# A change to a kernel

A Trainium2 kernel in raw Bass. Each change is traced through the code before it is run; then its result is given, and at the end why.

## The inputs

From the reference program:

~~~python
kernel_name = 'mk_prb_d1_jaxref_r8_c9dc63'
_drawn_inputs = setup_inputs
def setup_inputs(seed: int=0):
    np.random.seed(seed)
    _w = jnp.asarray
    def _L0_attn_setup():
        import jax, jax.numpy as jnp
        import numpy as np
        HEADS = 16
        SCALE = 8.0
        EPS = 1e-12
        def _l2norm(t):
            n = jnp.sqrt(jnp.sum(t * t, axis=-1, keepdims=True))
            return t / jnp.maximum(n, EPS)
        key = jax.random.key(seed)
        k0, k1, k2, k3, k4 = jax.random.split(key, 5)
        b, n, d = (1, 512, 128)
        w_scale = 1.0 / np.sqrt(d)
        return {'x': jax.random.normal(k0, (b, n, d), dtype=jnp.float32), 'Wq': jax.random.normal(k1, (d, d), dtype=jnp.float32) * w_scale, 'Wk': jax.random.normal(k2, (d, d), dtype=jnp.float32) * w_scale, 'Wv': jax.random.normal(k3, (d, d), dtype=jnp.float32) * w_scale, 'Wo': jax.random.normal(k4, (d, d), dtype=jnp.float32) * w_scale}
    _L0_attn_in = _L0_attn_setup()
    def _L0_ffn_setup():
        import jax, jax.numpy as jnp
        import numpy as np
        B, S, H, M, E, K = (4, 256, 128, 512, 8, 2)
        key = jax.random.key(seed)
        ks = jax.random.split(key, 6)
        x = jax.random.normal(ks[0], (B, S, H), dtype=jnp.float32)
        Wr = jax.random.normal(ks[1], (E, H), dtype=jnp.float32) * (1.0 / np.sqrt(H))
        W1 = jax.random.normal(ks[2], (E, M, H), dtype=jnp.float32) * np.sqrt(2.0 / (H + M))
        b1 = jax.random.normal(ks[3], (E, M), dtype=jnp.float32) * 1e-06
        W2 = jax.random.normal(ks[4], (E, H, M), dtype=jnp.float32) * np.sqrt(2.0 / (H + M))
        b2 = jax.random.normal(ks[5], (E, H), dtype=jnp.float32) * 1e-06
        return {'x': x, 'Wr': Wr, 'W1': W1, 'b1': b1, 'W2': W2, 'b2': b2}
    _L0_ffn_in = _L0_ffn_setup()
    _d = {'L0_attn_x': _L0_attn_in['x'], 'L0_attn_Wq': _L0_attn_in['Wq'], 'L0_attn_Wk': _L0_attn_in['Wk'], 'L0_attn_Wv': _L0_attn_in['Wv'], 'L0_attn_Wo': _L0_attn_in['Wo'], 'L0_ffn_Wr': _L0_ffn_in['Wr'], 'L0_ffn_W1': _L0_ffn_in['W1'], 'L0_ffn_b1': _L0_ffn_in['b1'], 'L0_ffn_W2': _L0_ffn_in['W2'], 'L0_ffn_b2': _L0_ffn_in['b2']}
    _x0 = _d['L0_attn_x']
    _d['L0_attn_x'] = jax.random.normal(jax.random.fold_in(jax.random.key(seed), 1), (16, 512, 128), dtype=_x0.dtype)
    del _x0
    return _d
def setup_inputs(seed=0):
    import zlib
    import numpy as np
    out = dict(_drawn_inputs(seed))
    spreads = {}
    factors = {}
    for name, (base, spread) in spreads.items():
        noise = np.random.default_rng([zlib.crc32(name.encode()), seed]).standard_normal(out[name].shape)
        drawn = base * np.exp(spread * noise) if base else spread * noise
        out[name] = jnp.asarray(drawn.astype(out[name].dtype))
    for name, factor in factors.items():
        out[name] = (out[name] * factor).astype(out[name].dtype)
    return out
~~~

## The kernel

This version passes the check below. Parts that the changes do not touch are left out, as marked.

~~~python
from contextlib import ExitStack
import concourse.bass as bass
from concourse import mybir
P = 128
ALU = mybir.AluOpType
ACT = mybir.ActivationFunctionType
AX = mybir.AxisListType
F32 = mybir.dt.float32
F16 = mybir.dt.float16
I32 = mybir.dt.int32
U16 = mybir.dt.uint16
def build(nc, x, Wq, Wk, Wv, Wo, Wr, W1, b1, W2_, b2, out):
    NB, N, D = x.shape
    E, M, _ = W1.shape
    H, DH = 16, D // 16
    TB = N // P
    T = NB * TB
    QH, NQ = 4, H // 4
    MC = M // P
    TOPK = 2
    FJ = 2
    FT = FJ * P
    FSH = FT.bit_length() - 1
    FFN_TILES = (TOPK * NB * N + E * (FT - 1)) // FT
    SLOTS = FFN_TILES * FT
    HALF = NB // 2
    EARLY = (TOPK * HALF * N - E * (FT - 1) + FT - 1) // FT
    COVER = (TOPK * HALF * N + E * (FT - 1)) // FT
    RETURN0 = COVER + 2
    BACK0 = RETURN0 + 4
    MOVES = TB * TOPK
    MORE = MOVES + 1
    SENT = MOVES + MORE * (HALF - 1)
    LEAD = 4
    SCALE, NORM_EPS, LN_EPS = 8.0, 1e-12, 1e-5
    UP = 64.0
    NQK = 2 * H
    WV0, WEND = E + 2 * D, E + 3 * D
    B1C, W2C, B2C = M, M + MC, 2 * M + MC
    WX = B2C + D
    ST = 4 * TB
    SELECT = 11
    UN = 5
    UW = 1024
    PARTS = [(0, 0, P, P, N - P), (0, 0, 0, 0, P), (1, 1, P, P, N - P), (3, 1, 0, 3 * P, P), (2, 4, 0, 2 * P, 2 * P)]
    KEPT = [0, 2, 1, 3, 4]
    VW = 2 * DH + 2
    with ExitStack() as ctx:
        def sb(name, shape, dt=F32):
            return ctx.enter_context(nc.sbuf_tensor(name, shape, dt))
        def sem(name):
            return ctx.enter_context(nc.semaphore(name))
        def sems(names):
            return [sem(n) for n in names.split()]
        def pair(name):
            return [sem(f"{name}{s}") for s in range(2)]
        def dram(name, shape, dt=F32):
            return nc.dram_tensor(name, shape, dt).ap()
        xn_rows = dram("xn_rows", [NB, N, 2 * D], U16)
        xn_cols = dram("xn_cols", [NB, D, N])
        slot_x = dram("slot_x", [SLOTS + E * FT, 2 * D], U16)
        slot_y = dram("slot_y", [SLOTS, D])
        identf = sb("identf", [P, P])
        identh = sb("identh", [P, P], F16)
        before = sb("before", [P, P], F16)
        ones = sb("ones", [P, P], F16)
        causal = sb("causal", [P, P])
        zeros = sb("zeros", [P, D])
        back = sb("back", [P, E])
        consti = sb("consti", [P, E + 1], I32)
        residue = sb("residue", [P, E], F16)
        wall = sb("wall", [P, WEND])
        wo = sb("wo", [P, D])
        wexp = sb("wexp", [P, E, WX])
        b1n = sb("b1n", [E * MC, P])
        acc = sb("acc", [P, T, D])
        xs = sb("xs", [P, 2, 2, TB, D])
        bst = sb("bst", [P, 2, TB, 6])
        mv = sb("mv", [P, 2, TB, 2])
        std = sb("std", [P, 2, TB])
        rstd = sb("rstd", [P, 2, TB])
        xns = sb("xns", [P, 2, TB, D])
        xts = sb("xts", [P, 2, 2, N])
# ... lines 84 to 93 left out
        whole = xns[:].bitcast(U16).rearrange("p s t (d x) -> p s t x d", x=2)
# ... lines 95 to 97 left out
        mark = sb("mark", [P, ST, E])
# ... lines 99 to 102 left out
        cnt = sb("cnt", [P, 5, 3, 2 * E])
        cnti = sb("cnti", [P, 3, E], I32)
        counts = sb("counts", [P, 2, E])
        upto = sb("upto", [P, 4, E])
        ends = sb("ends", [P, 3, E])
        begins = sb("begins", [P, 3, E])
        jumps = sb("jumps", [P, 2, E])
        tile_at = sb("tile_at", [P, 1])
        weight = sb("weight", [P, 3 * E])
        past = sb("past", [P, 3 * E])
        expert = sb("expert", [P, 1])
        pick = sb("pick", [P, P], F16)
        slots = sb("slots", [P, T, TOPK], I32)
        gate = sb("gate", [P, TOPK, T])
        tile_i = sb("tile_i", [P, FFN_TILES], I32)
        lastf = sb("lastf", [P, 4, E])
        last_i = sb("last_i", [P, E], I32)
        xt = sb("xt", [P, N])
        rnb = sb("rnb", [P, TB, NQK])
        qn = sb("qn", [P, NQK, DH])
        dup = sb("dup", [P, TB, 2, H, 4 * DH], F16)
        qks = sb("qks", [P, 2, 2, NQ, N], F16)
        v = sb("v", [P, 2, TB * H, VW])
# ... lines 126 to 148 left out
        psum = ctx.enter_context(nc.psum_tensor("psum", [P, 8, 512], F32))
        score = [psum[:, 2 * s:2 * s + 2, :].rearrange("p a b -> p (a b)") for s in range(2)]
        ps_o, ps_out, ps_pc = psum[:, 4, :], psum[:, 6, :], psum[:, 7, :]
        ps_octet = [ps_o, ps_pc]
        ps_proj = [psum[:, 5 + (t in (1, 2)), :] for t in range(TB)]
        ps_last = [ps_out, psum[:, 5, :]]
        ps_pick = psum[:, 5, 3 * D:3 * D + FFN_TILES]
        made, zero_made = sems("made zero_made")
        w_in, wv_in, acc_in, b1_in, b2_in, wn_in = sems("w_in wv_in acc_in b1_in b2_in wn_in")
        rows_out = pair("rows_out")
        xs_in, cols_out = [pair("xs_in0"), pair("xs_in1")], [pair("cols_out0"), pair("cols_out1")]
        stats, mv_ready, std_ready, rstd_ready, xn_ready, split_done = sems("stats mv_ready std_ready rstd_ready xn_ready split_done")
        tr_done, xts_ready, joint_done, sq_ready, ss_ready = sems("tr_done xts_ready joint_done sq_ready ss_ready")
        norms_ready, zeroed, padded, halves, sel, selected = sems("norms_ready zeroed padded halves sel selected")
        wtr_done, wt_ready, btr_done, bt_ready = sems("wtr_done wt_ready btr_done bt_ready")
        r_step, counted, totals_read, placed = sems("r_step counted totals_read placed")
        ends_ready, last_step, lasts_ready, routed = sems("ends_ready last_step lasts_ready routed")
        residue_ready, later_ready = sems("residue_ready later_ready")
        gap_exp, = sems("gap_exp")
        pick_ready, picked, plan_ready = sems("pick_ready picked plan_ready")
        xt_in, proj_done, rn_done, qn_done, proj_evac = sems("xt_in proj_done rn_done qn_done proj_evac")
        hi_done, dup_done = sems("hi_done dup_done")
        qk_turned = [sem(f"qk_turned{t}") for t in range(TB)]
# ... lines 172 to 179 left out
        def some(count):
            return not isinstance(count, int) or count > 0
        def counted_by(eng, count):
            return count if isinstance(count, int) else eng.to_reg(count)
        def known(i, value):
            return isinstance(i, int) and i == value
        def at(i, n=1):
            return slice(i, i + n) if isinstance(i, int) else bass.ds(i, n)
        def batch_rows(t, b):
            return t.rearrange("b (t p) d -> p (b t) d", p=P)[:, at(TB * b, TB), :]
        def batch_cols(b):
            return xn_cols.rearrange("b d n -> d b n")[:, at(b), :].rearrange("d b n -> d (b n)")
        def tile_rows(t, k):
            return t.rearrange("(u p) d -> p u d", p=P)[:, at(FJ * k, FJ), :]
        def stage_a(eng, step):
            for i in range(4):
                step(i, i % 2, i // 2)
            with eng.Fori(2, NB // 4 - 1) as j:
                step(2 * j, 0, j)
                step(2 * j + 1, 1, j)
            for i in range(NB // 2 - 2, NB // 2):
                step(i, i % 2, i // 2)
# ... lines 202 to 217 left out
        def expert_tiles(eng, step):
            for k in range(4):
                step(k, k % 2)
            with eng.Fori(2, FFN_TILES // 2 - 1) as i:
                step(2 * i, 0)
                step(2 * i + 1, 1)
            for k in range(2 * (FFN_TILES // 2 - 1), FFN_TILES):
                step(k, k % 2)
        @block.sync
        def _(sp):
            def load_x(i, par):
                for s in range(2):
                    if some(2 * i + s - 3):
                        sp.wait_ge(xn_ready, 2 * i + s - 3)
                    sp.dma_start(xs[:, par, s], batch_rows(x, 2 * i + s)).then_inc(xs_in[par][s], 16)
            def load_weights(i):
                if some(2 * i):
                    sp.wait_ge(wtr_done, 2 * i)
                w1_e = W1.rearrange("e (c m) d -> m (e c) d", m=P)[:, at(MC * i, MC), :]
                sp.dma_start(w1n, w1_e).then_inc(wn_in, 16)
                w2_e = W2_.rearrange("e d m -> d e m")[:, at(i), :].rearrange("d e m -> d (e m)")
                sp.dma_start(w2n, w2_e).then_inc(wn_in, 16)
            def store(i, par):
                for s in range(2):
                    sp.wait_ge(split_done, 2 * i + s + 1)
                    sp.dma_start(batch_rows(xn_rows, 2 * i + s), split[:, s].rearrange("p t x d -> p t (x d)")).then_inc(rows_out[s], 16)
                for s in range(2):
                    sp.wait_ge(xts_ready, 2 * i + s + 1)
                    sp.dma_start(batch_cols(2 * i + s), xts[:, par, s]).then_inc(cols_out[par][s], 16)
            def step(i, par, j):
                if not known(i, 0):
                    store(i - 1, 1 - par)
                load_weights(i)
                if not (known(i, NB // 2 - 2) or known(i, NB // 2 - 1)):
                    load_x(i + 2, par)
# ... lines 253 to 259 left out
            def load_xt(b):
                if some(TB * b):
                    sp.wait_ge(proj_done, TB * b)
                sp.dma_start(xt[:], batch_cols(b)).then_inc(xt_in, 16)
            sp.wait_ge(cols_out[0][0], 16 * (NB // 4))
            load_xt(0)
            store(NB // 2 - 1, 1)
            sp.dma_start(b1n[:], b1.rearrange("e (c m) -> (e c) m", m=P)).then_inc(b1_in, 16)
            b2_all = b2.rearrange("e d -> (e d)").rearrange("(a e d) -> a e d", a=1, e=E).broadcast_to([P, E, D])
            sp.dma_start(wexp[:, :, B2C:WX], b2_all).then_inc(b2_in, 16)
            sp.wait_ge(zero_made, 1)
            for k in range(2 * QH):
                r = 32 * (k % QH) + 2 * DH * (k // QH)
                sp.dma_start(wo[r:r + 2 * DH, :], Wo[2 * DH * k:2 * DH * (k + 1), :]).then_inc(wo_in, 16)
            spare = slot_x.rearrange("(u p) d -> p u d", p=P)[:, TOPK * T:SLOTS // P, :]
            nothing = zeros[:].bitcast(U16).rearrange("p (a d) -> p a d", a=1).broadcast_to([P, SLOTS // P - TOPK * T, 2 * D])
            sp.dma_start(spare, nothing).then_inc(zeroed, 16)
            for s in range(2):
                for par in range(2):
                    sp.wait_ge(cols_out[par][s], 16 * (NB // 4))
                sp.wait_ge(rows_out[s], 16 * (NB // 2))
            def load_rows(m, j):
                if some(8 * MOVES * (m - j)):
                    sp.wait_ge(moved[j], 8 * MOVES * (m - j))
                sp.dma_start(halves_of_rows[:, j, 0], batch_rows(xn_rows, m)).then_inc(rows_in[j], 16)
            sp.wait_ge(norms_ready, NB)
            load_rows(0, 0)
            load_rows(1, 1)
            load_xt(1)
            def turn_qk(b, t, par):
                tiles, units = counted_by(sp, TB * b + t + 1), counted_by(sp, UN * NQ * (b - 1))
                sp.wait_ge(made, 1)
                sp.wait_ge(dup_done, tiles)
                if some(b - 1):
                    sp.wait_ge(scored, units)
                sp.wait_ge(made, 1)
                to = qks[:, par].rearrange("p s q n -> p (s q) n")[:, :, t * P:(t + 1) * P]
                sp.dma_start_transpose(to, dup[:, t].rearrange("p s h c -> p (s h c)")).then_inc(qk_turned[t], 16)
            for t in range(TB):
                turn_qk(0, t, 0)
            sp.wait_ge(zeroed, 16)
            sp.wait_ge(lasts_ready, 1)
            for e in range(E):
                k = sp.value_load(last_i[0:1, e:e + 1], min_val=0, max_val=FFN_TILES + E - 1)
                nothing = zeros[:].bitcast(U16).rearrange("p (a d) -> p a d", a=1).broadcast_to([P, FJ, 2 * D])
                sp.dma_start(tile_rows(slot_x, k), nothing).then_inc(padded, 16)
            def load_acc(first, tiles):
                acc_rows = x.rearrange("b (t p) d -> p (b t) d", p=P)
                sp.dma_start(acc[:, first:first + tiles, :], acc_rows[:, first:first + tiles, :]).then_inc(acc_in, 16)
            load_acc(0, T // 2)
            def store_out(m):
                sp.wait_ge(added, m + 1)
                sp.dma_start(batch_rows(out, m), acc[:, at(TB * m, TB), :]).then_inc(stored, 16)
            rows_at = {(1, 1): 2, (2, 1): 3, (3, 1): 4, (4, 1): 5, (5, 0): 6, (5, 3): 7, (6, 3): 8, (7, 3): 9}
            def rows_due(b, t):
                if (b, t) in rows_at:
                    load_rows(rows_at[b, t], rows_at[b, t] % 2)
            def load_tile(k, s):
                if some(k - 1):
                    sp.wait_ge(xgt_ready, k - 1)
                sp.dma_start_transpose(xg[:, s], slot_x[FT * k:FT * (k + 1), :] if isinstance(k, int)
                                       else slot_x[bass.ds(FT * k, FT), :]).then_inc(xg_in[s], 16)
            def first_tiles():
                for j in range(2):
                    sp.wait_ge(moved[j], 8 * MOVES * HALF)
                for k in range(2):
                    load_tile(k, k)
# ... lines 327 to 345 left out
            def store_tile(k, s):
                sp.wait_ge(ys_ready, k + 1)
                sp.dma_start(tile_rows(slot_y, k), ys[:, s]).then_inc(y_out[s], 16)
# ... lines 349 to 377 left out
            for h in range(2):
                sp.wait_ge(added, NB + h)
                first = TB * (NB - 1) + TB // 2 * h
                half = batch_rows(out, NB - 1)[:, TB // 2 * h:TB // 2 * (h + 1), :]
                sp.dma_start(half, acc[:, first:first + TB // 2, :]).then_inc(stored, 16)
            sp.wait_ge(stored, 16 * (NB + 1))
        @block.gpsimd
        def _(pool):
            pool.memset(zeros[:], 0.0).then_inc(zero_made, 1)
            pool.memset(identf[:], 1.0)
            pool.memset(identh[:], 1.0)
            pool.memset(before[:], 1.0)
            pool.memset(causal[:], 1.0)
            pool.memset(v[:], 0.0)
            pool.iota(consti[:, 0:E], pattern=[[-1, E]], base=E, channel_multiplier=0)
            pool.iota(consti[:, E:], pattern=[[1, 1]], base=0, channel_multiplier=FT)
            pool.memset(upto[:], 0.0)
            pool.memset(weight[:], 1.0)
            pool.memset(ones[:], 1.0).then_inc(made, 1)
            pool.wait_ge(made, 1)
            for m in (identf, identh):
                pool.affine_select(out=m[:], in_=m[:], compare_op=ALU.is_equal, fill=0.0, base=0,
                                   pattern=[[-1, P]], channel_multiplier=1)
            pool.affine_select(out=before[:], in_=before[:], compare_op=ALU.is_gt, fill=0.0, base=0,
                               pattern=[[1, P]], channel_multiplier=-1)
            pool.affine_select(out=causal[:], in_=causal[:], compare_op=ALU.is_ge, fill=0.0, base=0,
                               pattern=[[1, P]], channel_multiplier=-1).then_inc(made, 1)
            pool.tensor_copy(back[:], consti[:, 0:E])
            pool.tensor_copy(tile_at[:], consti[:, E:])
            pool.memset(weight[:, E - 1:E], 1.0 - E)
            pool.memset(weight[:, 2 * E - 1:2 * E], 1.0 - E)
            pool.memset(weight[:, 3 * E - 1:3 * E], 0.0)
            pool.memset(v[:, :, :, DH:DH + 1], 1.0)
            pool.memset(cnt[:], 0.0).then_inc(made, 1)
            pool.wait_ge(residue_ready, 2)
            pool.wait_ge(xn_ready, 2)
            for c in range(T * E // P):
                same = residue[:].rearrange("p (a e) -> p a e", a=1).broadcast_to([P, T, E])
                ins = pool.affine_select(out=later[:, c], in_=same, compare_op=ALU.is_gt, fill=0.0, base=-P * c,
                                         pattern=[[E, T], [1, E]], channel_multiplier=-1)
            ins.then_inc(later_ready, 1)
            def sum_squares(i, par):
                if not (known(i, NB // 2 - 2) or known(i, NB // 2 - 1)):
                    count = counted_by(pool, 2 * i + 6)
                    pool.wait_ge(xn_ready, count)
                for s in range(2):
                    b = 2 * i + s
                    src = sq[:, par, s].rearrange("p t (h d) -> p t h d", d=DH)
                    count = counted_by(pool, TB * (b + 1))
                    pool.wait_ge(made, 1)
                    pool.wait_ge(sq_ready, count)
                    if some(b):
                        count = counted_by(pool, b)
                        pool.wait_ge(ss_ready, count)
                    pool.tensor_tensor(half_sums, src[:, :, :, 0:4], src[:, :, :, 4:8], ALU.add).then_inc(halves, 1)
                    pool.wait_ge(halves, 2 * b + 1)
                    pool.tensor_tensor(quarter_sums, half_sums[:, :, :, 0:2], half_sums[:, :, :, 2:4], ALU.add)\
                        .then_inc(halves, 1)
                    pool.wait_ge(halves, 2 * b + 2)
                    if some(b - 1):
                        pool.wait_ge(norms_ready, b - 1)
                    pool.tensor_tensor(sums[:, s], quarter_sums[:, :, :, 0], quarter_sums[:, :, :, 1], ALU.add)\
                        .then_inc(ss_ready, 1)
            def step(i, par, j):
                if not known(i, 0):
                    sum_squares(i - 1, 1 - par)
            stage_a(pool, step)
            sum_squares(NB // 2 - 1, 1)
            steps = 0
            def stepped(ins):
                nonlocal steps
                steps += 1
                ins.then_inc(last_step, 1)
                pool.wait_ge(last_step, steps)
            pool.wait_ge(ends_ready, 1)
            sizes = cnt[:, 1, :, E:]
            pool.tensor_scalar(lastf[:, 1], counts[:, 1], 0.0, None, ALU.is_gt)
            pool.tensor_scalar(mark[:, 0, :], sizes[:, 1], 0.0, None, ALU.is_gt)
            pool.tensor_scalar(mark[:, 1, :], sizes[:, 2], 0.0, None, ALU.is_gt)
            stepped(pool.tensor_tensor(lastf[:, 0], ends[:, 1], ends[:, 0], ALU.subtract))
            stepped(pool.tensor_tensor(lastf[:, 0], lastf[:, 0], mark[:, 0, :], ALU.mult))
            stepped(pool.tensor_tensor(lastf[:, 0], lastf[:, 0], ends[:, 0], ALU.add))
            stepped(pool.tensor_tensor(lastf[:, 2], ends[:, 2], lastf[:, 0], ALU.subtract))
            stepped(pool.tensor_tensor(lastf[:, 2], lastf[:, 2], mark[:, 1, :], ALU.mult))
            stepped(pool.tensor_tensor(lastf[:, 0], lastf[:, 0], lastf[:, 2], ALU.add))
            stepped(pool.tensor_scalar(lastf[:, 0], lastf[:, 0], 1.0 / FT, -1.0, ALU.mult, ALU.add))
            stepped(pool.tensor_tensor(lastf[:, 2], lastf[:, 0], back[:], ALU.add))
            stepped(pool.tensor_scalar(lastf[:, 3], lastf[:, 2], -float(FFN_TILES + E), None, ALU.add))
            stepped(pool.tensor_tensor(lastf[:, 3], lastf[:, 3], lastf[:, 1], ALU.mult))
            stepped(pool.tensor_tensor(lastf[:, 3], lastf[:, 3], back[:], ALU.subtract))
            pool.tensor_scalar(last_i[:], lastf[:, 3], float(FFN_TILES + E), None, ALU.add).then_inc(lasts_ready, 1)
            def move(m, j, o, back, early=False):
                if o == 0:
                    before_it = 8 * MOVES * ((NB + m if back else m) - j)
                    if some(before_it):
                        pool.wait_ge(moved[j], before_it)
                    if back:
                        pool.tensor_copy(idx[:, j], slots[:, at(TB * m, TB), :]).then_inc(idx_ready, 1)
                        count = counted_by(pool, m + 1)
                        pool.wait_ge(made, 1)
                        pool.wait_ge(idx_ready, count)
                        count = counted_by(pool, MOVES * (m - 1))
                        pool.wait_ge(made, 1)
                        if some(count):
                            pool.wait_ge(combined, count)
                    else:
                        pool.wait_ge(rows_in[j], 8 * (m - j) + 16)
                t, c = o // TOPK, o % TOPK
                done = slot_y[0:COVER * FT, :] if early else slot_y
                where = bass.IndirectOffsetOnAxis(ap=idx[:, j, t, c:c + 1] if back else slots[:, TB * m + t, c:c + 1], axis=0)
                if back:
                    pool.indirect_dma_start(rows[:, j, c, t, :], None, done, where).then_inc(moved[j], 16)
                else:
                    pool.indirect_dma_start(slot_x, where, halves_of_rows[:, j, 0, t, :], None).then_inc(moved[j], 16)
            def exps_done(count):
                count = counted_by(pool, count)
                pool.wait_ge(made, 1)
                pool.wait_ge(exp_done, count)
            def mask_inner(n, w, u):
                exps_done(UN * n + u + 1)
                p = prob[:, w % 2, KEPT[u], :].rearrange("p (r a c) -> p r a c", r=2, c=P)[:, :, 0:2]
                pool.affine_select(out=p, in_=p, compare_op=ALU.is_ge, fill=0.0, base=0,
                                   pattern=[[0, 2], [0, 2], [1, P]], channel_multiplier=-1).then_inc(masked, 1)
            def mask_first(n, w):
                exps_done(UN * n + 3)
                p = prob[:, w % 2, 0:2, :].rearrange("p u (r c) -> p (u r) c", r=2)[:, :, 0:P]
                pool.affine_select(out=p, in_=p, compare_op=ALU.is_ge, fill=0.0, base=0,
                                   pattern=[[0, QH], [1, P]], channel_multiplier=-1).then_inc(masked, 1)
            def send(b, w, place):
                turn_of = [(w, place) for w in range(NQ) for place in ((0, 1, 2) if w == NQ - 1 else (0, 2))]
                if (w, place) in turn_of:
                    piece = MOVES + MORE * (b - 1) + turn_of.index((w, place))
                    move(piece // MOVES, piece // MOVES % 2, piece % MOVES, False)
            def body(b, par, second=False, last=False):
                if known(b, HALF):
                    for s in range(2):
                        pool.wait_ge(y_out[s], 16 * ((FFN_TILES + 1 - s) // 2))
                for w in range(NQ):
                    n = NQ * b + w
                    for half in range(2):
                        if half == 0:
                            mask_inner(n, w, 1)
                        else:
                            mask_first(n, w)
                            if not second and not known(b, 0):
                                send(b, w, 1)
                            mask_inner(n, w, 3)
                        slot = 2 * w + half
                        if known(b, 0) and slot == 3:
                            pool.wait_ge(routed, 1)
                            pool.wait_ge(padded, 16 * E)
                        if not second and not known(b, 0):
                            send(b, w, 0 if half == 0 else 2)
                            continue
                        order = [0], [1], [2], [3], [4], [5], [6], [7]
                        if known(b, 0):
                            order = [], [], [], [0, 1], [2, 3], [4, 5], [6], [7]
# ... lines 535 to 538 left out
            def at_tile(k, phase):
                if phase == 0:
                    if some(k - 1):
                        count = counted_by(pool, k - 1)
                        pool.wait_ge(made, 1)
                        pool.wait_ge(y_done, count)
                elif phase == 3:
                    count = counted_by(pool, MC * (k + 1))
                    pool.wait_ge(made, 1)
                    pool.wait_ge(gelu_done, count)
                else:
                    count = counted_by(pool, 2 * k + phase)
                    pool.wait_ge(made, 1)
                    pool.wait_ge(hid_done, count)
            def paced(m, j, k, back):
                if back:
                    beats = ((0, 0), (0, 2), (1, 0), (1, 1), (2, 0), (2, 1), (2, 3), (3, 1)) if j == 0 else \
                        ((0, 2), (1, 0), (1, 2), (1, 3), (2, 1), (2, 3), (3, 0), (3, 2))
                else:
                    beats = (0, 0), (0, 1), (0, 3), (1, 0), (1, 2), (1, 3), (2, 1), (2, 2)
                for o in range(MOVES):
                    tile, phase = beats[o]
                    if some(k + tile + 1):
                        at_tile(k + tile, phase)
                    move(m, j, o, back, early=back)
# ... lines 564 to 581 left out
            def deviation(i):
                for s in range(2):
                    act.wait_ge(mv_ready, 2 * i + s + 1)
                    act.activation(std[:, s], mv[:, s, :, 1], ACT.Sqrt).then_inc(std_ready, 1)
            def part_rows(i, s):
                act.wait_ge(xn_ready, 2 * i + s + 1)
                if some(16 * i):
                    act.wait_ge(rows_out[s], 16 * i)
                act.copy(split[:, s], whole[:, s]).then_inc(split_done, 1)
            def squares(i, par, s):
                for t in range(TB):
                    tile = TB * (2 * i + s) + t
                    if t == 0 and some(2 * i + s - 3):
                        act.wait_ge(ss_ready, 2 * i + s - 3)
                    act.wait_ge(joint_done, tile + 1)
                    act.activation(sq[:, par, s, t, :], psum[:, 2 + t, E:WV0], ACT.Square)
                    act.copy(logits[:, at(tile), :], psum[:, 2 + t, 0:E].rearrange("p (a e) -> p a e", a=1))\
                        .then_inc(sq_ready, 1)
            def roots(i):
                for s in range(2):
                    act.wait_ge(ss_ready, 2 * i + s + 1)
                    act.activation(norms[:, at(TB * (2 * i + s), TB), :], sums[:, s], ACT.Sqrt, scale=1.0 / UP ** 2)\
                        .then_inc(norms_ready, 1)
# ... lines 605 to 631 left out
            def body(b, par, second=False, last=False):
                for q in range(NQ):
                    n = NQ * b + q
                    for u in range(UN):
                        act.wait_ge(scored, UN * n + u + 1)
                        if u == 0:
                            if some(n - 1):
                                act.wait_ge(pv_done, n - 1)
                        act.activation(prob[:, q % 2, KEPT[u], :], score[(q + u) % 2], ACT.Exp,
                                       scale=SCALE / UP ** 2).then_inc(exp_done, 1)
            def gelus(k, s):
                for c in range(MC):
                    if c % 2 == 0:
                        act.wait_ge(hid_done, 2 * k + c // 2 + 1)
                    if c == 0:
                        if some(k - 1):
                            act.wait_ge(y_done, k - 1)
                    act.activation(hs[:, s, c, :], psum[:, 2 * s + c // 2, (c % 2) * FT:(c % 2 + 1) * FT],
                                   ACT.Gelu, bias=ws[:, s, B1C + c:B1C + c + 1]).then_inc(gelu_done, 1)
            def between():
                act.wait_ge(selected, T // ST)
                act.activation(gapx[:, 0, :], gap[:], ACT.Exp).then_inc(gap_exp, 1)
                expert_tiles(act, gelus)
# ... lines 655 to 658 left out
            def joint(i, par):
                for s in range(2):
                    pe.wait_ge(xts_ready, 2 * i + s + 1)
                    for t in range(TB):
                        tile = TB * (2 * i + s) + t
                        if some(tile - TB + 1):
                            pe.wait_ge(sq_ready, tile - TB + 1)
                        pe.matmul(psum[:, 2 + t, 0:WV0], xts[:, par, s, t * P:(t + 1) * P], wall[:, 0:WV0],
                                  start=True, stop=True).then_inc(joint_done, 1)
# ... lines 668 to 747 left out
            def out_project(b, projected):
                pe.wait_ge(ot_ready, b + 1)
                pe.wait_ge(proj_evac, projected)
                for t in range(TB):
                    mm = pe.matmul(ps_out[:, t * D:(t + 1) * D], ot[:, t * P:(t + 1) * P], wo[:],
                                   start=True, stop=True)
                mm.then_inc(outp_done, 1)
# ... lines 755 to 832 left out
                def hidden(k, s):
                    pe.wait_ge(xgt_ready, k + 1)
                    pe.wait_ge(w1_ready, k + 1)
                    if some(MC * (k - 1)):
                        pe.wait_ge(gelu_done, MC * (k - 1))
                    for c in range(MC):
                        mm = pe.matmul(psum[:, 2 * s + c // 2, (c % 2) * FT:(c % 2 + 1) * FT],
                                       ws[:, s, c * P:(c + 1) * P], xgt[:, s, :], start=True, stop=True)
                        if c % 2:
                            mm.then_inc(hid_done, 1)
# ... lines 843 to 857 left out
                def step(k, s):
                    hidden(k, s)
                    if not known(k, 0):
                        outputs(k - 1, 1 - s)
# ... lines 862 to 873 left out
        def _(dve):
            back_t = back[:].rearrange("p (a e) -> p a e", a=1).broadcast_to([P, ST, E])
            def by_expert(ap):
                return ap.rearrange("p (t a) -> p t a", a=1).broadcast_to([P, ST, E])
# ... lines 878 to 942 left out
            def step(i, par, j):
                normalise(i, par)
                if not known(i, NB // 2 - 1):
                    statistics(i + 1, 1 - par, j + par)
                if known(i, 3):
                    dve.wait_ge(made, 3)
                if par == 1 and not known(i, 1):
                    select(j - 1, 0)
                if par == 0 and not (known(i, 0) or known(i, 2)):
                    select(j - 2, 1)
# ... lines 953 to 960 left out
            def next_step():
                nonlocal steps
                steps += 1
                return steps
            def scale_of(b):
                if some(TB * b):
                    dve.wait_ge(qn_done, TB * b)
                dve.tensor_scalar(rnb[:], norms[:, at(TB * b, TB), :], NORM_EPS / UP, None, ALU.max)\
                    .then_inc(rn_done, 1)
                dve.wait_ge(rn_done, 2 * b + 1)
                dve.reciprocal(rnb[:], rnb[:]).then_inc(rn_done, 1)
# ... lines 972 to 987 left out
                def twice(ap):
                    return ap.rearrange("p h (a d) -> p h a d", a=1).broadcast_to([P, H, 2, DH])
# ... lines 990 to 999 left out
            select(T // ST - 2, 1)
            dve.wait_ge(norms_ready, 1)
            scale_of(0)
            prepare(0, 0, 0)
# ... lines 1004 to 1013 left out
            dve.wait_ge(counted, 2)
            def stepped(ins):
                ins.then_inc(r_step, 1)
                dve.wait_ge(r_step, next_step())
            stepped(dve.tensor_copy(counts[:], ps_o[:, 0:2 * E].rearrange("p (c e) -> p c e", c=2)))
# ... lines 1019 to 1029 left out
            running = cnt[:, level, :, E:]
            whole, part = running[:, 0, E - 1:E], running[:, 1, E - 1:E]
            dve.tensor_copy(ends[:, 0], running[:, 0])
            dve.tensor_scalar(ends[:, 1], running[:, 1], whole, None, ALU.add)
            stepped(dve.tensor_scalar(ends[:, 2], running[:, 2], whole, part, ALU.add, ALU.add))
            stepped(dve.tensor_tensor(begins[:], ends[:], sizes, ALU.subtract))
            dve.sem_inc(ends_ready, 1)
            stepped(dve.tensor_tensor(begins[:], begins[:], upto[:, 0:3], ALU.subtract))
            stepped(dve.tensor_tensor(jumps[:], begins[:, 1:3], begins[:, 0:2], ALU.subtract))
            dve.wait_ge(placed, 1)
            dve.wait_ge(norms_ready, NB)
            ranks = ps_pc.rearrange("p (h t e) -> p h t e", h=2, e=E)
            ahead = logits[:].rearrange("p (h t) e -> p h t e", h=2)
            at_rank = place.rearrange("p (h t) e -> p h t e", h=2)
            def of_halves(ap):
                return ap.rearrange("p h (a e) -> p h a e", a=1).broadcast_to([P, 2, T // 2, E])
            dve.tensor_tensor(ahead, ranks, of_halves(upto[:, 1:3]), ALU.is_ge)
# ... lines 1047 to 1049 left out
            for c in range(TOPK):
                dve.tensor_tensor(mine, hot[:, c], place, ALU.mult).then_inc(r_step, 1)
                dve.wait_ge(r_step, next_step())
                with nc.allow_low_precision(reason="one number that isn't zero, and whole"):
                    dve.tensor_reduce(slots[:, :, c], mine, AX.X, ALU.add).then_inc(r_step, 1)
                dve.wait_ge(r_step, next_step())
            dve.memset(ps_o, 0.0).then_inc(r_step, 1)
            dve.wait_ge(r_step, next_step())
            dve.sem_inc(routed, 1)
            def pick_tiles():
                stepped(dve.tensor_scalar(past[:], ends[:].rearrange("p c e -> p (c e)"), tile_at[:], None, ALU.is_le))
                stepped(dve.tensor_tensor(past[:], past[:], weight[:], ALU.mult))
                stepped(dve.tensor_reduce(expert[:], past[:], AX.X, ALU.add))
                dve.tensor_scalar(pick[:], ones[:], expert[:], None, ALU.mult).then_inc(pick_ready, 1)
            def write_plan():
                dve.wait_ge(picked, 1)
                dve.tensor_copy(tile_i[:], ps_pick).then_inc(plan_ready, 1)
            def mask2(n, q):
                dve.wait_ge(exp_done, UN * (n + 1))
                p = prob[:, q % 2, QH, :].rearrange("p (g c) -> p g c", g=QH)[:, :, 0:P]
                dve.tensor_tensor(p, p, causal[:].rearrange("p (a c) -> p a c", a=1).broadcast_to([P, QH, P]), ALU.mult)\
                    .then_inc(masked2, 1)
# ... lines 1072 to 1088 left out
            def turn_divided(b):
                dve.wait_ge(norm_done, 2 * b + 2)
                if some(b):
                    dve.wait_ge(outp_done, b)
                dve.transpose(ot, divided).then_inc(ot_ready, 1)
            def add_attention(b, combines):
                dve.wait_ge(outp_done, b + 1)
                if some(combines):
                    dve.wait_ge(combined, combines)
                if known(b, 0):
                    dve.wait_ge(acc_in, 16)
                a = acc[:, at(TB * b, TB), :]
                dve.tensor_tensor(a, ps_out.rearrange("p (t d) -> p t d", t=TB), a, ALU.add).then_inc(added, 1)
# ... lines 1102 to 1157 left out
                def copy_w1(k, s):
                    e = dve.value_load(tile_i[0:1, at(k)], min_val=0, max_val=E - 1)
                    if some(k - 1):
                        dve.wait_ge(hid_done, 2 * (k - 1))
                        dve.wait_ge(gelu_done, MC * (k - 1))
                    dve.tensor_copy(ws[:, s:s + 1, 0:W2C], wexp[:, at(e), 0:W2C]).then_inc(w1_ready, 1)
                    return e
                def copy_w2(k, s, e):
                    if some(k - 1):
                        dve.wait_ge(y_done, k - 1)
                        dve.wait_ge(ys_ready, k - 1)
                    dve.tensor_copy(ws[:, s:s + 1, W2C:WX], wexp[:, at(e), W2C:WX]).then_inc(w2_ready, 1)
                def copy_x(k, s):
                    landed = counted_by(dve, 8 * (k - s) + 16)
                    dve.wait_ge(made, 1)
                    dve.wait_ge(xg_in[s], landed)
                    if some(2 * (k - 1)):
                        dve.wait_ge(hid_done, 2 * (k - 1))
                    dve.tensor_copy(xgt_halves[:, s], xg[:, s]).then_inc(xgt_ready, 1)
                def copy_y(k, s):
                    dve.wait_ge(y_done, k + 1)
                    if some(8 * (k - s)):
                        dve.wait_ge(y_out[s], 8 * (k - s))
                    bias = ws[:, s:s + 1, B2C:WX].broadcast_to([P, FJ, D])
                    dve.tensor_tensor(ys[:, s], psum[:, 6 + s, 0:FT].rearrange("p (j d) -> p j d", j=FJ), bias, ALU.add)\
                        .then_inc(ys_ready, 1)
                def share_gates():
                    dve.wait_ge(gap_exp, 1)
                    dve.tensor_scalar(gapx[:, 1], gapx[:, 0], 1.0, None, ALU.add).then_inc(r_step, 1)
                    dve.wait_ge(r_step, next_step())
                    dve.reciprocal(gate[:, 0], gapx[:, 1]).then_inc(r_step, 1)
                    dve.wait_ge(r_step, next_step())
                    dve.tensor_tensor(gate[:, 1], gate[:, 0], gapx[:, 0], ALU.mult).then_inc(r_step, 1)
                    dve.wait_ge(r_step, next_step())
# ... lines 1192 to 1195 left out
                def step(k, s):
                    more = not isinstance(k, int) or k + 1 < FFN_TILES
                    if more:
                        e = copy_w1(k + 1, 1 - s)
                        copy_x(k + 1, 1 - s)
                    if not known(k, 0):
                        copy_y(k - 1, 1 - s)
                    if more:
                        copy_w2(k + 1, 1 - s, e)
# ... lines 1205 to 1249 left out
            def add_half(h):
                dve.wait_ge(outp_done, NB + h)
                if h == 0:
                    dve.wait_ge(combined, MOVES * NB)
                first = TB * (NB - 1) + TB // 2 * h
                a = acc[:, first:first + TB // 2, :]
                whole = ps_last[h].rearrange("p (t d) -> p t d", t=TB)
                dve.tensor_tensor(a, whole[:, TB // 2 * h:TB // 2 * (h + 1), :], a, ALU.add).then_inc(added, 1)
# ... lines 1258 to 1262 left out
_INS = ["L0_attn_x", "L0_attn_Wq", "L0_attn_Wk", "L0_attn_Wv", "L0_attn_Wo", "L0_ffn_Wr", "L0_ffn_W1", "L0_ffn_b1",
        "L0_ffn_W2", "L0_ffn_b2"]
def kernel(**inputs):
# ... lines 1266 to 1270 left out
    for name in _INS:
        a = _np.ascontiguousarray(inputs[name])
        arrays[f"in_{name}"] = a
        args.append(nc.dram_tensor(f"in_{name}", a.shape, mybir.dt.from_np(a.dtype), kind="ExternalInput").ap())
    shape = arrays["in_L0_attn_x"].shape
    args.append(nc.dram_tensor("out_0", shape, F32, kind="ExternalOutput").ap())
# ... lines 1277 to 1280 left out
~~~

## The check

Each version is built for the chip and then run in the instruction-level simulator with its race detector on. The run must end, and the outputs must be finite and agree with the reference within bounds. A version can fail by a data race, a semaphore race, a deadlock, NaN or inf, wrong values, a read of memory that it has not written, or a refusal by the build. The simulator fills memory that was never written with NaN and refuses most reads of bytes that still belong to an earlier tile. The race detector takes semaphore waits and drains, with what follows from them, as order. Queue order serves between TensorE's matmuls and transposes, except in the row-tile case below; on another engine it does not order a compute instruction's write after an earlier compute instruction's read, whatever the distance. It also counts as data races, when nothing orders them, two engines on one PSUM bank and 32-partition quadrant, reads included; two matmuls from different row tiles of one tiling mode into one bank and quadrant; and two Pool instructions in which different Q7 cores both read or both write the same 16 partitions, the cores being counted from each operand's start partition. A wait on an engine's compute instruction covers its earlier compute instructions. Most reads of SBUF or PSUM bytes last written under another tensor's name are refused, padding included.

## Change 1, to the kernel above

~~~diff
--- before.py
+++ after.py
@@ -42,6 +42,7 @@
     SELECT = 11
     UN = 5
     UW = 1024
+    CHUNK = E * FT // P
     PARTS = [(0, 0, P, P, N - P), (0, 0, 0, 0, P), (1, 1, P, P, N - P), (3, 1, 0, 3 * P, P), (2, 4, 0, 2 * P, 2 * P)]
     KEPT = [0, 2, 1, 3, 4]
     VW = 2 * DH + 2
@@ -60,12 +61,12 @@
         xn_cols = dram("xn_cols", [NB, D, N])
         slot_x = dram("slot_x", [SLOTS + E * FT, 2 * D], U16)
         slot_y = dram("slot_y", [SLOTS, D])
+        chunks = slot_x.rearrange("(c r) d -> c (r d)", r=CHUNK)
         identf = sb("identf", [P, P])
         identh = sb("identh", [P, P], F16)
         before = sb("before", [P, P], F16)
         ones = sb("ones", [P, P], F16)
         causal = sb("causal", [P, P])
-        zeros = sb("zeros", [P, D])
         back = sb("back", [P, E])
         consti = sb("consti", [P, E + 1], I32)
         residue = sb("residue", [P, E], F16)
@@ -74,6 +75,12 @@
         wexp = sb("wexp", [P, E, WX])
         b1n = sb("b1n", [E * MC, P])
         acc = sb("acc", [P, T, D])
+        blank = acc[:, T - CHUNK:T, :].rearrange("p t d -> p (t d)")
+        my_expert = sb("my_expert", [P, E])
+        my_chunk = sb("my_chunk", [P, E])
+        chunk_i = sb("chunk_i", [P, E], I32)
+        last_end = sb("last_end", [P, 2, E])
+        pad_at = sb("pad_at", [P, 1], I32)
         xs = sb("xs", [P, 2, 2, TB, D])
         bst = sb("bst", [P, 2, TB, 6])
         mv = sb("mv", [P, 2, TB, 2])
@@ -115,8 +122,6 @@
         slots = sb("slots", [P, T, TOPK], I32)
         gate = sb("gate", [P, TOPK, T])
         tile_i = sb("tile_i", [P, FFN_TILES], I32)
-        lastf = sb("lastf", [P, 4, E])
-        last_i = sb("last_i", [P, E], I32)
         xt = sb("xt", [P, N])
         rnb = sb("rnb", [P, TB, NQK])
         qn = sb("qn", [P, NQK, DH])
@@ -153,16 +158,17 @@
         ps_proj = [psum[:, 5 + (t in (1, 2)), :] for t in range(TB)]
         ps_last = [ps_out, psum[:, 5, :]]
         ps_pick = psum[:, 5, 3 * D:3 * D + FFN_TILES]
-        made, zero_made = sems("made zero_made")
+        made = sem("made")
         w_in, wv_in, acc_in, b1_in, b2_in, wn_in = sems("w_in wv_in acc_in b1_in b2_in wn_in")
         rows_out = pair("rows_out")
         xs_in, cols_out = [pair("xs_in0"), pair("xs_in1")], [pair("cols_out0"), pair("cols_out1")]
         stats, mv_ready, std_ready, rstd_ready, xn_ready, split_done = sems("stats mv_ready std_ready rstd_ready xn_ready split_done")
         tr_done, xts_ready, joint_done, sq_ready, ss_ready = sems("tr_done xts_ready joint_done sq_ready ss_ready")
-        norms_ready, zeroed, padded, halves, sel, selected = sems("norms_ready zeroed padded halves sel selected")
+        norms_ready, halves, sel, selected = sems("norms_ready halves sel selected")
+        blank_made, spared, pad_ready, padded = sems("blank_made spared pad_ready padded")
         wtr_done, wt_ready, btr_done, bt_ready = sems("wtr_done wt_ready btr_done bt_ready")
         r_step, counted, totals_read, placed = sems("r_step counted totals_read placed")
-        ends_ready, last_step, lasts_ready, routed = sems("ends_ready last_step lasts_ready routed")
+        routed = sem("routed")
         residue_ready, later_ready = sems("residue_ready later_ready")
         gap_exp, = sems("gap_exp")
         pick_ready, picked, plan_ready = sems("pick_ready picked plan_ready")
@@ -267,13 +273,12 @@
             sp.dma_start(b1n[:], b1.rearrange("e (c m) -> (e c) m", m=P)).then_inc(b1_in, 16)
             b2_all = b2.rearrange("e d -> (e d)").rearrange("(a e d) -> a e d", a=1, e=E).broadcast_to([P, E, D])
             sp.dma_start(wexp[:, :, B2C:WX], b2_all).then_inc(b2_in, 16)
-            sp.wait_ge(zero_made, 1)
             for k in range(2 * QH):
                 r = 32 * (k % QH) + 2 * DH * (k // QH)
                 sp.dma_start(wo[r:r + 2 * DH, :], Wo[2 * DH * k:2 * DH * (k + 1), :]).then_inc(wo_in, 16)
-            spare = slot_x.rearrange("(u p) d -> p u d", p=P)[:, TOPK * T:SLOTS // P, :]
-            nothing = zeros[:].bitcast(U16).rearrange("p (a d) -> p a d", a=1).broadcast_to([P, SLOTS // P - TOPK * T, 2 * D])
-            sp.dma_start(spare, nothing).then_inc(zeroed, 16)
+            sp.wait_ge(blank_made, 2)
+            spare = slot_x[TOPK * T * P:SLOTS, :].rearrange("(p r) d -> p (r d)", p=P)
+            sp.dma_start(spare, blank.bitcast(U16)[:, 0:2 * D * (SLOTS // P - TOPK * T)]).then_inc(spared, 16)
             for s in range(2):
                 for par in range(2):
                     sp.wait_ge(cols_out[par][s], 16 * (NB // 4))
@@ -297,12 +302,6 @@
                 sp.dma_start_transpose(to, dup[:, t].rearrange("p s h c -> p (s h c)")).then_inc(qk_turned[t], 16)
             for t in range(TB):
                 turn_qk(0, t, 0)
-            sp.wait_ge(zeroed, 16)
-            sp.wait_ge(lasts_ready, 1)
-            for e in range(E):
-                k = sp.value_load(last_i[0:1, e:e + 1], min_val=0, max_val=FFN_TILES + E - 1)
-                nothing = zeros[:].bitcast(U16).rearrange("p (a d) -> p a d", a=1).broadcast_to([P, FJ, 2 * D])
-                sp.dma_start(tile_rows(slot_x, k), nothing).then_inc(padded, 16)
             def load_acc(first, tiles):
                 acc_rows = x.rearrange("b (t p) d -> p (b t) d", p=P)
                 sp.dma_start(acc[:, first:first + tiles, :], acc_rows[:, first:first + tiles, :]).then_inc(acc_in, 16)
@@ -383,7 +382,6 @@
             sp.wait_ge(stored, 16 * (NB + 1))
         @block.gpsimd
         def _(pool):
-            pool.memset(zeros[:], 0.0).then_inc(zero_made, 1)
             pool.memset(identf[:], 1.0)
             pool.memset(identh[:], 1.0)
             pool.memset(before[:], 1.0)
@@ -391,6 +389,8 @@
             pool.memset(v[:], 0.0)
             pool.iota(consti[:, 0:E], pattern=[[-1, E]], base=E, channel_multiplier=0)
             pool.iota(consti[:, E:], pattern=[[1, 1]], base=0, channel_multiplier=FT)
+            pool.iota(chunk_i[:], pattern=[[-P // E, E]], base=-P // E, channel_multiplier=1)
+            pool.memset(my_expert[:], 1.0)
             pool.memset(upto[:], 0.0)
             pool.memset(weight[:], 1.0)
             pool.memset(ones[:], 1.0).then_inc(made, 1)
@@ -402,13 +402,20 @@
                                pattern=[[1, P]], channel_multiplier=-1)
             pool.affine_select(out=causal[:], in_=causal[:], compare_op=ALU.is_ge, fill=0.0, base=0,
                                pattern=[[1, P]], channel_multiplier=-1).then_inc(made, 1)
+            pool.affine_select(out=my_expert[:], in_=my_expert[:], compare_op=ALU.is_ge, fill=0.0, base=0,
+                               pattern=[[-P // E, E]], channel_multiplier=1).then_inc(blank_made, 1)
+            pool.tensor_copy(my_chunk[:], chunk_i[:])
             pool.tensor_copy(back[:], consti[:, 0:E])
             pool.tensor_copy(tile_at[:], consti[:, E:])
             pool.memset(weight[:, E - 1:E], 1.0 - E)
             pool.memset(weight[:, 2 * E - 1:2 * E], 1.0 - E)
             pool.memset(weight[:, 3 * E - 1:3 * E], 0.0)
             pool.memset(v[:, :, :, DH:DH + 1], 1.0)
+            pool.wait_ge(blank_made, 1)
+            pool.affine_select(out=my_expert[:], in_=my_expert[:], compare_op=ALU.is_gt, fill=0.0, base=P // E,
+                               pattern=[[P // E, E]], channel_multiplier=-1)
             pool.memset(cnt[:], 0.0).then_inc(made, 1)
+            pool.memset(blank, 0.0).then_inc(blank_made, 1)
             pool.wait_ge(residue_ready, 2)
             pool.wait_ge(xn_ready, 2)
             for c in range(T * E // P):
@@ -443,29 +450,11 @@
                     sum_squares(i - 1, 1 - par)
             stage_a(pool, step)
             sum_squares(NB // 2 - 1, 1)
-            steps = 0
-            def stepped(ins):
-                nonlocal steps
-                steps += 1
-                ins.then_inc(last_step, 1)
-                pool.wait_ge(last_step, steps)
-            pool.wait_ge(ends_ready, 1)
-            sizes = cnt[:, 1, :, E:]
-            pool.tensor_scalar(lastf[:, 1], counts[:, 1], 0.0, None, ALU.is_gt)
-            pool.tensor_scalar(mark[:, 0, :], sizes[:, 1], 0.0, None, ALU.is_gt)
-            pool.tensor_scalar(mark[:, 1, :], sizes[:, 2], 0.0, None, ALU.is_gt)
-            stepped(pool.tensor_tensor(lastf[:, 0], ends[:, 1], ends[:, 0], ALU.subtract))
-            stepped(pool.tensor_tensor(lastf[:, 0], lastf[:, 0], mark[:, 0, :], ALU.mult))
-            stepped(pool.tensor_tensor(lastf[:, 0], lastf[:, 0], ends[:, 0], ALU.add))
-            stepped(pool.tensor_tensor(lastf[:, 2], ends[:, 2], lastf[:, 0], ALU.subtract))
-            stepped(pool.tensor_tensor(lastf[:, 2], lastf[:, 2], mark[:, 1, :], ALU.mult))
-            stepped(pool.tensor_tensor(lastf[:, 0], lastf[:, 0], lastf[:, 2], ALU.add))
-            stepped(pool.tensor_scalar(lastf[:, 0], lastf[:, 0], 1.0 / FT, -1.0, ALU.mult, ALU.add))
-            stepped(pool.tensor_tensor(lastf[:, 2], lastf[:, 0], back[:], ALU.add))
-            stepped(pool.tensor_scalar(lastf[:, 3], lastf[:, 2], -float(FFN_TILES + E), None, ALU.add))
-            stepped(pool.tensor_tensor(lastf[:, 3], lastf[:, 3], lastf[:, 1], ALU.mult))
-            stepped(pool.tensor_tensor(lastf[:, 3], lastf[:, 3], back[:], ALU.subtract))
-            pool.tensor_scalar(last_i[:], lastf[:, 3], float(FFN_TILES + E), None, ALU.add).then_inc(lasts_ready, 1)
+            def pad_last_tiles():
+                pool.wait_ge(pad_ready, 1)
+                pool.wait_ge(spared, 16)
+                pool.indirect_dma_start(chunks, bass.IndirectOffsetOnAxis(ap=pad_at[:], axis=0), blank.bitcast(U16), None)\
+                    .then_inc(padded, 16)
             def move(m, j, o, back, early=False):
                 if o == 0:
                     before_it = 8 * MOVES * ((NB + m if back else m) - j)
@@ -515,6 +504,8 @@
                 for w in range(NQ):
                     n = NQ * b + w
                     for half in range(2):
+                        if half == 0 and known(b, 0) and w == 0:
+                            pad_last_tiles()
                         if half == 0:
                             mask_inner(n, w, 1)
                         else:
@@ -525,7 +516,7 @@
                         slot = 2 * w + half
                         if known(b, 0) and slot == 3:
                             pool.wait_ge(routed, 1)
-                            pool.wait_ge(padded, 16 * E)
+                            pool.wait_ge(padded, 16)
                         if not second and not known(b, 0):
                             send(b, w, 0 if half == 0 else 2)
                             continue
@@ -1033,9 +1024,18 @@
             dve.tensor_scalar(ends[:, 1], running[:, 1], whole, None, ALU.add)
             stepped(dve.tensor_scalar(ends[:, 2], running[:, 2], whole, part, ALU.add, ALU.add))
             stepped(dve.tensor_tensor(begins[:], ends[:], sizes, ALU.subtract))
-            dve.sem_inc(ends_ready, 1)
             stepped(dve.tensor_tensor(begins[:], begins[:], upto[:, 0:3], ALU.subtract))
-            stepped(dve.tensor_tensor(jumps[:], begins[:, 1:3], begins[:, 0:2], ALU.subtract))
+            dve.tensor_tensor(jumps[:], begins[:, 1:3], begins[:, 0:2], ALU.subtract)
+            stepped(dve.scalar_tensor_tensor(out=last_end[:], in0=sizes[:, 1:3], scalar=0.0, in1=ends[:, 1:3],
+                                             op0=ALU.is_gt, op1=ALU.mult))
+            stepped(dve.scalar_tensor_tensor(out=last_end[:, 0], in0=last_end[:, 0], scalar=float(FT), in1=last_end[:, 1],
+                                             op0=ALU.max, op1=ALU.max))
+            stepped(dve.tensor_tensor(last_end[:, 0], last_end[:, 0], ends[:, 0], ALU.max))
+            stepped(dve.scalar_tensor_tensor(out=last_end[:, 0], in0=last_end[:, 0], scalar=1.0 / CHUNK, in1=my_chunk[:],
+                                             op0=ALU.mult, op1=ALU.add))
+            stepped(dve.tensor_tensor(last_end[:, 0], last_end[:, 0], my_expert[:], ALU.mult))
+            with nc.allow_low_precision(reason="one number that isn't zero, and whole"):
+                dve.tensor_reduce(pad_at[:], last_end[:, 0], AX.X, ALU.add).then_inc(pad_ready, 1)
             dve.wait_ge(placed, 1)
             dve.wait_ge(norms_ready, NB)
             ranks = ps_pc.rearrange("p (h t e) -> p h t e", h=2, e=E)
~~~

### Trace

1. Hunks in order.
 - Constant `CHUNK = E * FT // P`.
 - DRAM view `chunks` of `slot_x`; `zeros` dropped.
 - View `blank` over `acc[:, T - CHUNK:T, :]`; new SBUF tensors `my_expert`, `my_chunk`, `chunk_i`, `last_end`, `pad_at`.
 - `lastf`, `last_i` dropped.
 - Semaphores: `zero_made`, `zeroed`, `ends_ready`, `last_step`, `lasts_ready` out; `blank_made`, `spared`, `pad_ready` in.
 - SP: the spare rows are zeroed from `blank`; eight padding DMAs and two waits removed ahead of `load_acc`.
 - Pool setup: zeros memset out, iota, memsets and two selects in.
 - Pool: the `lastf` chain replaced by `pad_last_tiles`, called at b=0, w=0; `padded` now waited at 16.
 - DVE: the padding index computed after `begins`.

2. Sizes. NB=16, T=64, FT=256, E=8. FFN_TILES = (16384+2040)//256 = 71, SLOTS = 18176, `slot_x` has 20224 rows. CHUNK = 16, and 20224/16 = 1264, so `chunks` is [1264, 4096] U16. `blank` is 16*128 = 2048 fp32 per partition, 4096 as U16, which equals one chunk row. The spare range is 16384 to 18176, 1792 rows, 14 per partition, 3584 elements; the source slice is 2*128*(142-128) = 3584. Shapes agree. Both views are contiguous in DRAM, and each SBUF view stays inside its partition row.

3. Do the masks select 16 partitions per expert? The first select keeps p - 16e >= 0. The second keeps 16 + 16e - p > 0. Their product is 1 for p in [16e, 16e+15]. `chunk_i` is p - 16e - 16, so on those partitions it runs from -16 to -1. For p=0, e=0 it is -16; for p=127, e=7 it is -1.

4. Order in the Pool setup. `memset(my_expert)` and the iota precede `ones ... then_inc(made, 1)`, and `pool.wait_ge(made, 1)` covers them. The first select increments `blank_made` to 1, and `pool.wait_ge(blank_made, 1)` stands before the in-place second select. That select and the `my_chunk` copy precede `memset(cnt[:]...)` which brings `made` to 3. DVE has `dve.wait_ge(made, 3)` at step 3, long before reading either. The operands are SBUF and start at partition 0, so the cores keep their own partitions.

5. Who writes `blank` before the DMAs? `pool.memset(blank, 0.0).then_inc(blank_made, 1)` makes 2, and SP has `sp.wait_ge(blank_made, 2)`. Only Pool increments, the second after its own wait on the first. The padding DMA is issued by Pool after `pool.wait_ge(spared, 16)`; `spared` follows SP's wait, so the memset is ordered before this read too. Name is `acc` for both write and read.

6. DVE index values. `last_end[:]` = (sizes>0) * ends for classes 1 and 2. Then max(max(class 1, 256), class 2), then max with `ends[:, 0]`. The old chain chose class 2's end when present, else class 1's, else class 0's. By `ends[:, 1] = running1 + whole` and `ends[:, 2]` adding both totals, later classes never end below earlier ones, so the maximum chooses the same. Suppose an end of 2304: 2304/16 = 144, minus 16..1 gives chunks 128..143, rows 2048 to 2303, exactly that tile. The division is by a power of two, so exact. Multiplication by `my_expert` leaves one term per partition, and the reduction to I32 yields it.

7. What about an expert with no rows? The old code sent it to dummy tile 71+e. Now it takes `ends[:, 0]` or 256, perhaps another expert's tile. Would that wipe real rows, and do repeated indices matter? All data scatters start after `pool.wait_ge(padded, 16)`, since `order` is empty for slots 0, 1 and 2 at b=0. Zeroed rows are then overwritten. The Trainium skill says only one duplicate writer lands, and every source row is zero. The lowest index is 256/16 - 16 = 0; the highest is 18176/16 - 1 = 1135 < 1264. In bounds.

8. Are unused whole tiles still zero? They begin at or above 16384 used slots, inside the spare range. `spared` at 16 precedes the padding, and padding precedes moves, so the DRAM writes form one chain.

9. DVE ordering. `jumps` no longer has its own step; it reads `begins`, and the next `stepped` instruction's wait covers it before any use. Every in-place update of `last_end` is stepped, and the reduction follows the last wait. `next_step()` counts calls, so the extra steps shift DVE's waits consistently. `scalar_tensor_tensor` takes SBUF fp32 operands from partition 0; the I32 output sits inside `allow_low_precision`.

10. Deadlock? Pool waits `pad_ready` before `mask_inner(0, 0, 1)`. DVE posts it before `placed`, `norms_ready` NB and any mask-dependent step printed there. It needs `counted` 2, whose Pool input `later_ready` was posted before stage A. `spared` needs only SP's earlier queue and `blank_made`, posted before Pool's `residue_ready` wait. `padded` receives 16 from a single DMA, and the wait is 16. No cycle in these lines.

11. Does loading `acc` collide with `blank`? `load_acc(0, T // 2)` fills tiles 0..31; `blank` is 48..63. The second half's load is left out. Its rows are first needed at batch 8. Pool's masks for n=2 come after its `padded` wait at slot 3; ACT's exp for n=3 waits `pv_done` for n=2. SP's `turn_qk(2, ...)` waits `scored` 20. So from batch 2's turn on SP stands behind `padded`, assuming the unseen PE lines wait on masks. `first_tiles` also waits on `moved`, after `padded`. A load earlier than that would race, but no printed line places it there.

12. Removed waits on SP: `zeroed` and `lasts_ready` also stood before `load_acc(0, T // 2)`, which can now run sooner. Does anything else use acc tiles 0..31 then? The printed users are `add_attention`, which waits `acc_in`, and the later stores. Aliases in the left-out allocation lines cannot be settled. The removed Pool reads of `ends`, `counts` and `mark` leave nothing behind. `zero_made` guarded only the old spare source among printed lines; wo's rows come wholly from DMA.

13. The index arithmetic, zero fill and semaphore chain hold. The riskiest new access is the scatter reading `blank` inside `acc` while the second-half load comes later; Pool's `wait_ge(padded, 16)` before any move, with the SP waits downstream, closes it as far as the printed lines show. The remaining doubt is aliasing in unseen lines. The forecast is a pass.

Verdict before the run: it passes the check (chance of passing: 83 in 100).

### Result

The version passed the check. It also gave the right result on a Trainium2 chip.

## Why change 1 passed

A near version read memory that it had not written, or went out of bounds:

~~~text
RuntimeError: Attempt to read data for DRAM tensor slot_x accessed memory that's partially uninitialized
~~~

From that version to this one (the hunks that bear on the fault; 2 others are left out):

~~~diff
--- before.py
+++ after.py
@@ -43,4 +43,5 @@
     UN = 5
     UW = 1024
+    CHUNK = E * FT // P
     PARTS = [(0, 0, P, P, N - P), (0, 0, 0, 0, P), (1, 1, P, P, N - P), (3, 1, 0, 3 * P, P), (2, 4, 0, 2 * P, 2 * P)]
     KEPT = [0, 2, 1, 3, 4]
@@ -61,4 +62,5 @@
         slot_x = dram("slot_x", [SLOTS + E * FT, 2 * D], U16)
         slot_y = dram("slot_y", [SLOTS, D])
+        chunks = slot_x.rearrange("(c r) d -> c (r d)", r=CHUNK)
         identf = sb("identf", [P, P])
         identh = sb("identh", [P, P], F16)
@@ -74,4 +76,10 @@
         b1n = sb("b1n", [E * MC, P])
         acc = sb("acc", [P, T, D])
+        blank = acc[:, T - CHUNK:T, :].rearrange("p t d -> p (t d)")
+        my_expert = sb("my_expert", [P, E])
+        my_chunk = sb("my_chunk", [P, E])
+        chunk_i = sb("chunk_i", [P, E], I32)
+        last_end = sb("last_end", [P, 2, E])
+        pad_at = sb("pad_at", [P, 1], I32)
         xs = sb("xs", [P, 2, 2, TB, D])
         bst = sb("bst", [P, 2, TB, 6])
@@ -268,4 +277,7 @@
                 r = 32 * (k % QH) + 2 * DH * (k // QH)
                 sp.dma_start(wo[r:r + 2 * DH, :], Wo[2 * DH * k:2 * DH * (k + 1), :]).then_inc(wo_in, 16)
+            sp.wait_ge(blank_made, 2)
+            spare = slot_x[TOPK * T * P:SLOTS, :].rearrange("(p r) d -> p (r d)", p=P)
+            sp.dma_start(spare, blank.bitcast(U16)[:, 0:2 * D * (SLOTS // P - TOPK * T)]).then_inc(spared, 16)
             for s in range(2):
                 for par in range(2):
@@ -389,4 +403,7 @@
             pool.affine_select(out=causal[:], in_=causal[:], compare_op=ALU.is_ge, fill=0.0, base=0,
                                pattern=[[1, P]], channel_multiplier=-1).then_inc(made, 1)
+            pool.affine_select(out=my_expert[:], in_=my_expert[:], compare_op=ALU.is_ge, fill=0.0, base=0,
+                               pattern=[[-P // E, E]], channel_multiplier=1).then_inc(blank_made, 1)
+            pool.tensor_copy(my_chunk[:], chunk_i[:])
             pool.tensor_copy(back[:], consti[:, 0:E])
             pool.tensor_copy(tile_at[:], consti[:, E:])
@@ -395,5 +412,9 @@
             pool.memset(weight[:, 3 * E - 1:3 * E], 0.0)
             pool.memset(v[:, :, :, DH:DH + 1], 1.0)
+            pool.wait_ge(blank_made, 1)
+            pool.affine_select(out=my_expert[:], in_=my_expert[:], compare_op=ALU.is_gt, fill=0.0, base=P // E,
+                               pattern=[[P // E, E]], channel_multiplier=-1)
             pool.memset(cnt[:], 0.0).then_inc(made, 1)
+            pool.memset(blank, 0.0).then_inc(blank_made, 1)
             pool.wait_ge(residue_ready, 2)
             pool.wait_ge(xn_ready, 2)
@@ -430,4 +451,9 @@
             stage_a(pool, step)
             sum_squares(NB // 2 - 1, 1)
+            def pad_last_tiles():
+                pool.wait_ge(pad_ready, 1)
+                pool.wait_ge(spared, 16)
+                pool.indirect_dma_start(chunks, bass.IndirectOffsetOnAxis(ap=pad_at[:], axis=0), blank.bitcast(U16), None)\
+                    .then_inc(padded, 16)
             def move(m, j, o, back, early=False):
                 if o == 0:
@@ -479,4 +505,6 @@
                     n = NQ * b + w
                     for half in range(2):
+                        if half == 0 and known(b, 0) and w == 0:
+                            pad_last_tiles()
                         if half == 0:
                             mask_inner(n, w, 1)
@@ -489,4 +517,5 @@
                         if known(b, 0) and slot == 3:
                             pool.wait_ge(routed, 1)
+                            pool.wait_ge(padded, 16)
                         if not second and not known(b, 0):
                             send(b, w, 0 if half == 0 else 2)
@@ -997,5 +1026,15 @@
             stepped(dve.tensor_tensor(begins[:], ends[:], sizes, ALU.subtract))
             stepped(dve.tensor_tensor(begins[:], begins[:], upto[:, 0:3], ALU.subtract))
-            stepped(dve.tensor_tensor(jumps[:], begins[:, 1:3], begins[:, 0:2], ALU.subtract))
+            dve.tensor_tensor(jumps[:], begins[:, 1:3], begins[:, 0:2], ALU.subtract)
+            stepped(dve.scalar_tensor_tensor(out=last_end[:], in0=sizes[:, 1:3], scalar=0.0, in1=ends[:, 1:3],
+                                             op0=ALU.is_gt, op1=ALU.mult))
+            stepped(dve.scalar_tensor_tensor(out=last_end[:, 0], in0=last_end[:, 0], scalar=float(FT), in1=last_end[:, 1],
+                                             op0=ALU.max, op1=ALU.max))
+            stepped(dve.tensor_tensor(last_end[:, 0], last_end[:, 0], ends[:, 0], ALU.max))
+            stepped(dve.scalar_tensor_tensor(out=last_end[:, 0], in0=last_end[:, 0], scalar=1.0 / CHUNK, in1=my_chunk[:],
+                                             op0=ALU.mult, op1=ALU.add))
+            stepped(dve.tensor_tensor(last_end[:, 0], last_end[:, 0], my_expert[:], ALU.mult))
+            with nc.allow_low_precision(reason="one number that isn't zero, and whole"):
+                dve.tensor_reduce(pad_at[:], last_end[:, 0], AX.X, ALU.add).then_inc(pad_ready, 1)
             dve.wait_ge(placed, 1)
             dve.wait_ge(norms_ready, NB)
~~~

The place most easily broken is row coverage of `slot_x`. `load_tile` transposes whole 256-row tiles, while the `move` scatters write only 2 * 16 * 512 = 16384 of the 18176 rows. The near version keeps the scatters but drops both fills. Its run stops with "DRAM tensor slot_x accessed memory that's partially uninitialized"; the reader is likely `load_tile`, as the message names no instruction.

This version covers the rest. The `spare` DMA zeroes rows 16384 to 18175, which hold any wholly unused tile. `pad_last_tiles` scatters 128 chunks of 16 rows, 16 chunks per expert, over each expert's last tile, where the holes lie. `last_end` takes the largest end among the classes that hold rows, with `ends[:, 0]` and `float(FT)` as floors, so indices stay within 0 to 1135 of 1264.

An expert without rows may name another expert's tile. That is harmless: every source row is zero, and no real row has been written yet. `pool.wait_ge(padded, 16)` at slot 3 of batch 0 precedes every scatter, `pool.wait_ge(spared, 16)` precedes the padding, and SP's `sp.wait_ge(blank_made, 2)` precedes the spare fill.

The deciding rule, from the message, is that every row read must have been written; from the DMA skill page, a completion semaphore must order dependent DMAs.

The trace in hindsight. The forecast was right. Steps 6 to 8 decided it: tile choice, harmless duplicates, spare rows, and the `padded` wait before any scatter. Step 11 is false in "ACT's exp for n=3 waits `pv_done` for n=2": the line waits for n - 1 = 2, which by the two-slot use of `prob[:, q % 2` covers units 0 and 1. Its conclusion "from batch 2's turn on SP stands behind `padded`" therefore does not follow from that ACT wait; it rests on the step's assumption that the unseen PE lines wait on masks. Steps 11 to 13 rested on left-out lines for the second-half `acc` load and for aliases. The pass shows no race reported there in the simulator, and the chip run gave the right result.

To carry over. When a change replaces the zero fill of a scatter buffer, count the rows the scatters leave unwritten, check that the new fills cover every one for empty and partly filled groups, and find the completion wait that puts each fill before the real rows.
